# Dummy matmuls on TensorE to hold its clock up across the wait points between phases

A Trainium2 kernel in raw Bass, reviewed for correctness before it was run.

## The reference

~~~python
import numpy as np
import jax
import jax.numpy as jnp
def _softmax(x, axis=-1):
    return jax.nn.softmax(x, axis=axis)
def _gelu(x):
    return jax.nn.gelu(x, approximate=True)
def _silu(x):
    return jax.nn.silu(x)
def _sigmoid(x):
    return jax.nn.sigmoid(x)
def _layernorm(x, axis=-1, eps=1e-05):
    m = jnp.mean(x, axis=axis, keepdims=True)
    v = jnp.var(x, axis=axis, keepdims=True)
    return (x - m) / jnp.sqrt(v + eps)
def _scatter_add(tgt, idx, src, axis=0):
    return tgt.at[idx].add(src)
def _segment_sum(src, seg, n):
    return jax.ops.segment_sum(src, seg, n)
kernel_name = 'mk_gps_d1_gnn_r32_007abe'
def setup_inputs(seed: int=0):
    np.random.seed(seed)
    _w = jnp.asarray
    def _rec_inputs():
        import jax
        import jax.numpy as jnp
        _gk = jax.random.key(seed)
        x = -0.0002117 + 1 * jax.random.normal(jax.random.fold_in(_gk, 1), (3125, 256), jnp.float32)
        _s = jax.random.randint(jax.random.fold_in(_gk, 2), (25000,), 0, 3125, jnp.int32)
        _d = jax.random.randint(jax.random.fold_in(_gk, 3), (25000,), 0, 3125, jnp.int32)
        _loop = jnp.arange(3125, dtype=jnp.int32)
        src = jnp.concatenate([_s, _d, _loop])
        dst = jnp.concatenate([_d, _s, _loop])
        _o = jnp.argsort(dst, stable=True)
        src = src[_o]
        dst = dst[_o]
        return (x, src, dst)
    x, src, dst = _rec_inputs()
    def _L0_gnn_setup():
        import jax, jax.numpy as jnp
        import numpy as np
        N_NODES = 3125
        N_EDGES = 100000
        D = 256
        key = jax.random.key(seed)
        ks = jax.random.split(key, 6)
        x = jax.random.normal(ks[0], (N_NODES, D), dtype=jnp.float32)
        edge_src = jax.random.randint(ks[1], (N_EDGES,), 0, N_NODES, dtype=jnp.int32)
        edge_dst = jax.random.randint(ks[2], (N_EDGES,), 0, N_NODES, dtype=jnp.int32)
        w = jnp.ones((1,), dtype=jnp.float32) * 3.0
        W1 = jax.random.normal(ks[3], (64, D), dtype=jnp.float32) * 0.05
        W2 = jax.random.normal(ks[4], (32, 64), dtype=jnp.float32) * 0.1
        W3 = jax.random.normal(ks[5], (D, 32), dtype=jnp.float32) * 0.1
        return {'x': x, 'edge_src': edge_src, 'edge_dst': edge_dst, 'w': w, 'W1': W1, 'W2': W2, 'W3': W3}
    _L0_gnn_all = _L0_gnn_setup()
    _L0_gnn_in = {k: v for k, v in _L0_gnn_all.items() if k in ('w', 'W1', 'W2', 'W3')}
    del _L0_gnn_all
    def _L0_mix_setup():
        import jax, jax.numpy as jnp
        import numpy as np
        NUM_HEADS = 8
        key = jax.random.key(seed)
        ks = jax.random.split(key, 5)
        B, N, C = (8, 512, 256)
        x = jax.random.normal(ks[0], (B, N, C), dtype=jnp.float32)
        Wq = jax.random.normal(ks[1], (C, C), dtype=jnp.float32) * 0.02
        Wkv = jax.random.normal(ks[2], (2 * C, C), dtype=jnp.float32) * 0.02
        Wproj = jax.random.normal(ks[3], (C, C), dtype=jnp.float32) * 0.02
        bproj = jnp.zeros((C,), dtype=jnp.float32)
        return {'x': x, 'Wq': Wq, 'Wkv': Wkv, 'Wproj': Wproj, 'bproj': bproj}
    _L0_mix_all = _L0_mix_setup()
    _L0_mix_in = {k: v for k, v in _L0_mix_all.items() if k in ('Wq', 'Wkv', 'Wproj', 'bproj')}
    del _L0_mix_all
    def _L0_ffn_setup():
        import jax, jax.numpy as jnp
        import numpy as np
        NUM_EXPERTS = 8
        TOP_K = 2
        B, S, D = (8, 256, 256)
        def _moe(tokens, router_w, w1, b1, w2, b2):
            N = tokens.shape[0]
            E = router_w.shape[0]
            logits = tokens.astype(jnp.float32) @ router_w.astype(jnp.float32).T
            probs = jax.nn.softmax(logits, axis=-1)
            rw, re = jax.lax.top_k(probs, TOP_K)
            if TOP_K > 1:
                rw = rw / jnp.maximum(rw.sum(-1, keepdims=True), 1e-12)
            rw = rw.astype(tokens.dtype)
            combine = jnp.zeros((N, E), tokens.dtype).at[jnp.arange(N)[:, None], re].set(rw)
            out = tokens
            for e in range(E):
                h = jax.nn.gelu(tokens @ w1[e] + b1[e], approximate=False)
                y = h @ w2[e] + b2[e]
                out = out + combine[:, e:e + 1] * y
            return out
        key = jax.random.key(seed)
        ks = jax.random.split(key, 4)
        scale = 1.0 / np.sqrt(D).astype(np.float32)
        return {'input_embeddings': jax.random.normal(ks[0], (B, S, D), jnp.float32), 'router_w': jax.random.normal(ks[1], (NUM_EXPERTS, D), jnp.float32) * scale, 'w1': jax.random.normal(ks[2], (NUM_EXPERTS, D, D), jnp.float32) * scale, 'b1': jnp.zeros((NUM_EXPERTS, D), jnp.float32), 'w2': jax.random.normal(ks[3], (NUM_EXPERTS, D, D), jnp.float32) * scale, 'b2': jnp.zeros((NUM_EXPERTS, D), jnp.float32)}
    _L0_ffn_all = _L0_ffn_setup()
    _L0_ffn_in = {k: v for k, v in _L0_ffn_all.items() if k in ('router_w', 'w1', 'b1', 'w2', 'b2')}
    del _L0_ffn_all
    return {'x': x, 'src': src, 'dst': dst, 'L0_gnn_w': _L0_gnn_in['w'], 'L0_gnn_W1': _L0_gnn_in['W1'], 'L0_gnn_W2': _L0_gnn_in['W2'], 'L0_gnn_W3': _L0_gnn_in['W3'], 'L0_mix_Wq': _L0_mix_in['Wq'], 'L0_mix_Wkv': _L0_mix_in['Wkv'], 'L0_mix_Wproj': _L0_mix_in['Wproj'], 'L0_mix_bproj': _L0_mix_in['bproj'], 'L0_ffn_router_w': _L0_ffn_in['router_w'], 'L0_ffn_w1': _L0_ffn_in['w1'], 'L0_ffn_b1': _L0_ffn_in['b1'], 'L0_ffn_w2': _L0_ffn_in['w2'], 'L0_ffn_b2': _L0_ffn_in['b2']}
def reference(x, src, dst, L0_gnn_w, L0_gnn_W1, L0_gnn_W2, L0_gnn_W3, L0_mix_Wq, L0_mix_Wkv, L0_mix_Wproj, L0_mix_bproj, L0_ffn_router_w, L0_ffn_w1, L0_ffn_b1, L0_ffn_w2, L0_ffn_b2):
    import jax
    import jax.numpy as jnp
    def _L0_gnn_ref(x, edge_src, edge_dst, w, W1, W2, W3):
        import jax, jax.numpy as jnp
        import numpy as np
        N_NODES = 3125
        N_EDGES = 100000
        D = 256
        agg = jax.ops.segment_sum(x[edge_dst], edge_src, num_segments=N_NODES)
        y = agg + w * x
        h = jax.nn.relu(jnp.einsum('nd,hd->nh', y, W1))
        h = jax.nn.relu(jnp.einsum('nh,gh->ng', h, W2))
        h = jax.nn.relu(jnp.einsum('ng,og->no', h, W3))
        return h + x
    def _L0_mix_ref(x, Wq, Wkv, Wproj, bproj):
        import jax, jax.numpy as jnp
        import numpy as np
        NUM_HEADS = 8
        B, N, C = x.shape
        h = NUM_HEADS
        d = C // h
        q = jnp.einsum('bnc,oc->bno', x, Wq).reshape(B, N, h, d).transpose(0, 2, 1, 3)
        kv = jnp.einsum('bnc,oc->bno', x, Wkv).reshape(B, N, 2, h, d)
        k = kv[:, :, 0].transpose(0, 2, 1, 3)
        v = kv[:, :, 1].transpose(0, 2, 1, 3)
        q = jax.nn.elu(q) + 1.0
        k = jax.nn.elu(k) + 1.0
        k_sum = k.sum(axis=2)
        D_inv = 1.0 / jnp.maximum(jnp.einsum('bhnd,bhd->bhn', q, k_sum), 1e-06)
        context = jnp.einsum('bhnd,bhne->bhde', k, v)
        attn = jnp.einsum('bhnd,bhde->bhne', q, context) * D_inv[..., None]
        out = attn.transpose(0, 2, 1, 3).reshape(B, N, C)
        out = jnp.einsum('bnc,oc->bno', out, Wproj) + bproj
        return out
    def _L0_ffn_ref(input_embeddings, router_w, w1, b1, w2, b2):
        import jax, jax.numpy as jnp
        import numpy as np
        NUM_EXPERTS = 8
        TOP_K = 2
        B, S, D = (8, 256, 256)
        def _moe(tokens, router_w, w1, b1, w2, b2):
            N = tokens.shape[0]
            E = router_w.shape[0]
            logits = tokens.astype(jnp.float32) @ router_w.astype(jnp.float32).T
            probs = jax.nn.softmax(logits, axis=-1)
            rw, re = jax.lax.top_k(probs, TOP_K)
            if TOP_K > 1:
                rw = rw / jnp.maximum(rw.sum(-1, keepdims=True), 1e-12)
            rw = rw.astype(tokens.dtype)
            combine = jnp.zeros((N, E), tokens.dtype).at[jnp.arange(N)[:, None], re].set(rw)
            out = tokens
            for e in range(E):
                h = jax.nn.gelu(tokens @ w1[e] + b1[e], approximate=False)
                y = h @ w2[e] + b2[e]
                out = out + combine[:, e:e + 1] * y
            return out
        b, s, d = input_embeddings.shape
        tokens = input_embeddings.reshape(b * s, d)
        return _moe(tokens, router_w, w1, b1, w2, b2).reshape(b, s, d)
    xn = _layernorm(x, axis=-1)
    x = x + _L0_gnn_ref(xn, src, dst, L0_gnn_w, L0_gnn_W1, L0_gnn_W2, L0_gnn_W3) + _L0_mix_ref(xn[None], L0_mix_Wq, L0_mix_Wkv, L0_mix_Wproj, L0_mix_bproj)[0]
    x = x + _L0_ffn_ref(_layernorm(x, axis=-1)[None], L0_ffn_router_w, L0_ffn_w1, L0_ffn_b1, L0_ffn_w2, L0_ffn_b2)[0]
    return x
_drawn_inputs = setup_inputs
def setup_inputs(seed=0):
    import zlib
    import numpy as np
    out = dict(_drawn_inputs(seed))
    spreads = {'L0_mix_bproj': (0.0, 0.1), 'L0_ffn_b1': (0.0, 0.497), 'L0_ffn_b2': (0.0, 0.336)}
    factors = {'L0_mix_Wq': 8.0, 'L0_mix_Wkv': 8.0, 'L0_mix_Wproj': 8.0}
    for name, (base, spread) in spreads.items():
        noise = np.random.default_rng([zlib.crc32(name.encode()), seed]).standard_normal(out[name].shape)
        drawn = base * np.exp(spread * noise) if base else spread * noise
        out[name] = jnp.asarray(drawn.astype(out[name].dtype))
    for name, factor in factors.items():
        out[name] = (out[name] * factor).astype(out[name].dtype)
    return out
~~~

## The kernel before

This version passed the check below.

Parts that the change does not touch are left out, as marked.

~~~python
from contextlib import ExitStack
import concourse.bass as bass
import concourse.mybir as mybir
from concourse.alu_op_type import AluOpType as ALU
F32, F16, BF16 = mybir.dt.float32, mybir.dt.float16, mybir.dt.bfloat16
F32R = mybir.dt.float32r
I32, U32 = mybir.dt.int32, mybir.dt.uint32
ACT = mybir.ActivationFunctionType
AX_X = mybir.AxisListType.X
N, D = 3125, 256
NE = 53125
TP = 125
NT = N // TP
J = 5
G = NT // J
EC = NE // TP
P = 128
H1, H2 = 64, 32
NX = 8
HD = 32
NH = D // HD
EPS = 1e-5
MAGIC = 12582912.0
CB = 2 * TP
ROW = D + 5
W = 5
NG = N // W
NB = NG // TP
GT = TP // W
CODE = 16384
KW = 126
BLOCKS = [(0, 4), (4, 8), (8, 12), (12, 16), (16, 20), (20, 24), (24, 25)]
NBLK = len(BLOCKS)
HALF_TILES = 12
MC = 32
BETWEEN, EARLY = 1, 13
XB = 6
NCH = 2 * MC
CAP = P + N + 3
NULLS = MC - -(-N // P)
RR = NX * CAP + NULLS * P
NOWHERE = 4096.0
CTX0 = 128
assert NG == NB * TP and GT * W == TP and NE % TP == 0
def build(nc, a, out):
    ztab = nc.dram_tensor("ztab", (N, 3 * H1), BF16, kind="Internal").ap()
    codes = nc.dram_tensor("codes", (NE, 1), F32, kind="Internal").ap()
    xs = nc.dram_tensor("xs", (2 * RR, ROW), F32, kind="Internal").ap()
    with ExitStack() as ctx:
        def sb(name, shape, dt=F32):
            return ctx.enter_context(nc.sbuf_tensor(name, shape, dt))
        def sem(name):
            return ctx.enter_context(nc.semaphore(name))
        bank = [ctx.enter_context(nc.psum_tensor(f"bank{i}", [P, 512], F32)) for i in range(8)]
        agg = bank[0:3]
        lg_ps = bank[3]
        m0, m1, h0, h1 = bank[4:8]
        y0, y1, spare = bank[0:3]
        chunk_ps = (m0, m1)
        spread_ps, mix_ps = h0, h1
        den_ps = h0[0:TP, CB:CB + NH]
        by_token = [y0[0:TP, 0:D], y1[0:TP, 0:D], spare[0:TP, 0:D], y0[0:TP, D:2 * D], y1[0:TP, D:2 * D]]
        pos_ps = h1
        xt_ps, hid_ps, y_ps = (y0, y1), (m0, m1), (h0, h1)
        class Region:
            def __init__(self, name, words):
# ... lines 67 to 121 left out
        WROW = 4 * D + 2
# ... lines 123 to 157 left out
        same_head = sb("same_head", [P, P])
        zeros = sb("zeros", [P, 512], BF16)
        iota16 = sb("iota16", [P, P], BF16)
        iota_x = sb("iota_x", [TP, J, NX])
# ... lines 162 to 165 left out
        warm = sb("warm", [TP, 1])
        ones16 = sb("ones16", [P, P], BF16)
        before = sb("before", [TP, TP], BF16)
        token_of = sb("token_of", [TP, NT])
# ... lines 170 to 245 left out
        value_done, held_done, held_ready, turned, keys_done, spill_known = map(sem, (
            "value_done", "held_done", "held_ready", "turned", "keys_done", "spill_known"))
        pad_zeroed, wident_done, koh_done, loh_done, chunk_ready, adj_done = map(sem, (
            "pad_zeroed", "wident_done", "koh_done", "loh_done", "chunk_ready", "adj_done"))
        turned_in = [sem(f"turned_in{s}") for s in range(2)]
        summed, agg_ready = map(sem, ("summed", "agg_ready"))
# ... lines 252 to 258 left out
        g3_ready, x2_done, stats2_done, var2_done, std2_done, shift2_done, tk_done = map(sem, (
            "g3_ready", "x2_done", "stats2_done", "var2_done", "std2_done", "shift2_done", "tk_done"))
        t3_ready, tkT_done, lg_ready, lg_read, diff_done, ex_done, oh_done, pos_ready, pos_read = map(sem, (
            "t3_ready", "tkT_done", "lg_ready", "lg_read", "diff_done", "ex_done", "oh_done", "pos_ready", "pos_read"))
        slot_done, cum_done, cnt_ready, table_done = map(sem, (
            "slot_done", "cum_done", "cnt_ready", "table_done"))
        sent = [sem(f"sent{r2}") for r2 in range(2)]
        xch_in = [sem(f"xch_in{s}") for s in range(XB)]
        added = [sem(f"added{s}") for s in range(4)]
# ... lines 268 to 279 left out
        def h2_at(lo, hi, step=1):
            return h2T.rearrange("p (s n) -> p s n", n=TP)[:, lo:hi:step, :]
        def ps_at(ps, lo, hi, step=1):
            return ps[:, 0:4 * TP].rearrange("p (s n) -> p s n", n=TP)[:, lo:hi:step, :]
        def block_out(i):
            if i == NBLK - 1:
                return lg_ps[0:H1, 0:TP]
            half = i // 3
            return agg[i % 3][half * H1:(half + 1) * H1, 0:4 * TP]
        block = ctx.enter_context(nc.Block())
        @block.sync
        def _(sp):
# ... lines 292 to 340 left out
            for t in range(NT):
                sp.wait_ge(adj_done, NBLK * (t + 1))
                if t >= 2:
                    sp.wait_ge(summed, t - 1)
# ... lines 345 to 353 left out
            sp.wait_ge(nulls_stored, 64)
            sp.wait_ge(sent[0], NT * 16)
            for c in range(NCH):
                if c == MC:
                    sp.wait_ge(sent[1], NT * 16)
                load_chunk(c)
            for s in range(4):
                sp.wait_ge(added[s], NCH // 4 * 16)
        @block.gpsimd
        def _(pool):
# ... lines 364 to 366 left out
            nc.gpsimd.memset(ones[:], 1.0)
            nc.gpsimd.memset(zeros[:], 0.0)
            nc.gpsimd.memset(ones16[:], 1.0)
            for s in range(2):
                nc.gpsimd.memset(vb[:, s, :, P:P + 1], 1.0)
# ... lines 372 to 379 left out
            nc.gpsimd.iota(group_of[:], [[TP, NB]], base=0, channel_multiplier=1,
                           allow_small_or_imprecise_dtypes=True)
            nc.gpsimd.iota(group_dst[:], [[TP * W, NB]], base=0, channel_multiplier=W,
                           allow_small_or_imprecise_dtypes=True)
            nc.gpsimd.iota(iota16[:], [[1, P]], base=0, channel_multiplier=0,
                           allow_small_or_imprecise_dtypes=True)
            nc.gpsimd.iota(iota_x[:], [[0, J], [1, NX]], base=0, channel_multiplier=0,
                           allow_small_or_imprecise_dtypes=True).then_inc(iotas_set, 1)
            blocks = same_head[:].rearrange("p (b c) -> p b c", c=HD)
            nc.gpsimd.affine_select(out=blocks, in_=blocks, compare_op=ALU.is_ge, fill=0.0, base=0,
# ... lines 390 to 396 left out
            def set_tables():
# ... lines 398 to 400 left out
                nc.gpsimd.iota(token_of[:], [[TP, NT]], base=0, channel_multiplier=1,
                               allow_small_or_imprecise_dtypes=True).then_inc(rows_set, 1)
                nc.gpsimd.iota(base[:], [[RR, 2], [CAP, NX]], base=P, channel_multiplier=0,
                               allow_small_or_imprecise_dtypes=True)
                nc.gpsimd.iota(e_diff[:], [[1, NX], [-1, NX]], base=0, channel_multiplier=0,
                               allow_small_or_imprecise_dtypes=True)
                nc.gpsimd.iota(chunk_of[:], [[1, MC]], base=0, channel_multiplier=0,
                               allow_small_or_imprecise_dtypes=True)
                nc.gpsimd.iota(list_row[:, :, NX], [[RR, 2]], base=NX * CAP + NULLS * P - MC * P, channel_multiplier=0,
                               allow_small_or_imprecise_dtypes=True)
                nc.gpsimd.iota(chunk_row[:], [[P, MC]], base=0, channel_multiplier=0,
                               allow_small_or_imprecise_dtypes=True).then_inc(rows_set, 1)
                pool.wait_ge(rows_set, 4)
                nc.gpsimd.tensor_copy(rows[:, :, D], token_of[:]).then_inc(rows_set, 1)
# ... lines 415 to 487 left out
            def send(t, r2):
                nc.gpsimd.indirect_dma_start(xs, bass.IndirectOffsetOnAxis(slot_i[:, t, r2:r2 + 1], 0),
                                             rows[:, t, :], None).then_inc(sent[r2], 16)
            for g in range(G):
                pool.wait_ge(tk_done, (g + 1) * J)
# ... lines 493 to 514 left out
        def _(act):
# ... lines 516 to 522 left out
            def copy_transposed(t):
                act.wait_ge(t1_ready, t + 1)
                if t >= 2:
                    act.wait_ge(qv_ready, t - 1)
                nc.scalar.copy(xnT[:, t % 2, :, :], (m0, m1)[t % 2][:, 0:CB].rearrange("p (k n) -> p k n", k=2)
                               ).then_inc(t1_copied, 1)
            def read_projections(t):
# ... lines 530 to 554 left out
            def store_chunks(n):
                t, i = divmod(n, NBLK)
                lo, hi = BLOCKS[i]
                act.wait_ge(chunk_ready, n + 1)
# ... lines 559 to 564 left out
                nc.scalar.copy(to, chunk_ps[n % 2][:, 0:w * TP].rearrange("p (c t u) -> p c t u", c=w, t=NT)
                               ).then_inc(adj_done, 1)
            for t in range(-1, NT):
                if t == 0:
                    act.wait_ge(mout_ready, 1)
                    nc.scalar.copy(mout[:].rearrange("p c d -> p (c d)"), mix_ps[:]).then_inc(mout_done, 1)
                for i in range(NBLK):
                    if t + 1 < NT:
                        store_chunks(NBLK * (t + 1) + i)
            act.wait_ge(agg_ready, 1)
            for j in range(3):
                nc.scalar.activation(h1T[:, j * 4 * TP:(j + 1) * 4 * TP], agg[j][:, 0:4 * TP], ACT.Relu
                                     ).then_inc(h1_done, 1)
            nc.scalar.activation(h1T[0:H1, 3 * 4 * TP:3 * 4 * TP + TP], lg_ps[0:H1, 0:TP], ACT.Relu
                                 ).then_inc(h1_done, 1)
            act.wait_ge(ztab_stored, G * 16)
            act.wait_ge(g2_ready, 1)
            nc.scalar.activation(h2_at(0, 4)[0:64], ps_at(m0, 0, 4)[0:64], ACT.Relu)
            nc.scalar.activation(h2_at(0, 4, 2)[64:96], ps_at(m0, 0, 4, 2)[64:96], ACT.Relu).then_inc(h2_act, 1)
            act.wait_ge(g2_ready, 3)
            nc.scalar.activation(h2_at(4, 5)[0:64], ps_at(h0, 0, 1)[0:64], ACT.Relu)
# ... lines 586 to 594 left out
            def copy_tokens(g):
                if g >= 2:
                    act.wait_ge(lg_ready, g - 1)
                act.wait_ge(t3_ready, g + 1)
                for k, ps in enumerate((m0, m1)):
                    nc.scalar.copy(tkT[:, g % 2, k, 0:4 * TP], ps[:, 0:4 * TP]).then_inc(tkT_done, 1)
                nc.scalar.copy(tkT[:, g % 2, :, 4 * TP:5 * TP], h0[:, 0:CB].rearrange("p (k n) -> p k n", k=2)
                               ).then_inc(tkT_done, 1)
            token_scale(0)
            normalize_tokens(0)
# ... lines 605 to 635 left out
        def _(dve):
# ... lines 637 to 687 left out
            def find_rows():
                dve.wait_ge(iotas_set, 1)
                nc.vector.tensor_scalar(group_code[:], group_of[:], float(CODE), None, ALU.mult)
                dve.wait_ge(first_ready, 1)
                first = spare[0:TP, 0:TP].rearrange("p (a n) -> p a n", a=1).to_broadcast([TP, NB, TP])
                link(nc.vector.tensor_tensor(
                    cmpf, first, group_of[:].rearrange("p (b a) -> p b a", a=1).to_broadcast([TP, NB, TP]), ALU.is_lt))
# ... lines 695 to 723 left out
            def make_keys(second):
                if not second:
                    dve.wait_ge(held_ready, 1)
                    link(nc.vector.tensor_scalar(unheld[:], spare[:, 504:505], NE - 0.5, None, ALU.is_lt))
                    nc.vector.tensor_copy(spill[:], unheld[:]).then_inc(spill_known, 1)
                    link(nc.vector.tensor_scalar(unheld[:], unheld[:], 1.0e6, None, ALU.mult))
                lo, hi = (4 * TP, NG) if second else (0, 4 * TP)
                dve.wait_ge(turned, 2 if second else 1)
                n = hi - lo
                got = spare[:, 0:n]
                link(nc.vector.tensor_scalar(keyf[:, lo:hi], got, 1.0 / P, 0.5 / P - 0.5, ALU.mult, ALU.add))
                link(nc.vector.tensor_scalar(keyf[:, lo:hi], keyf[:, lo:hi], MAGIC, -MAGIC, ALU.add, ALU.add))
# ... lines 736 to 751 left out
            def key_onehots(t):
                if t >= 2:
                    dve.wait_ge(chunk_ready, NBLK * (t - 1))
                nc.vector.tensor_tensor(koh[:, t % 2, :, :].rearrange("p c (m u) -> p c m u", u=2), counting(KW),
                                        columns(keys, t, KW), ALU.is_equal).then_inc(koh_done, 1)
            def local_onehots(t):
                if t >= 2:
                    dve.wait_ge(chunk_ready, NBLK * (t - 1))
                nc.vector.tensor_tensor(loh[:, t % 2, :, :].rearrange("p c (m u) -> p c m u", u=2), counting(P),
                                        columns(locs, t, P), ALU.is_equal).then_inc(loh_done, 1)
# ... lines 762 to 809 left out
            dve.wait_ge(ctx_ready, 1)
            ctx_ps = lg_ps[:, CTX0:CTX0 + 2 * (P + 1)].rearrange("p (c n) -> p c n", c=2)
            for c in range(2):
                nc.vector.tensor_tensor(mctx[:, c, :], ctx_ps[:, c, 0:P], same_head[:], ALU.mult)
# ... lines 814 to 908 left out
            def choose(g):
                dve.wait_ge(lg_ready, g + 1)
                nc.vector.tensor_copy(lg[:].rearrange("p j x -> p (j x)"), lg_ps[0:TP, 0:J * NX]).then_inc(lg_read, 1)
                dve.wait_ge(lg_read, g + 1)
                for j in range(J):
                    last = nc.vector.max(top[:, j, :], lg[:, j, :])
# ... lines 915 to 958 left out
            dve.wait_ge(cnt_ready, 1)
            counts = lg_ps[0:1, 0:2 * NX].rearrange("p (r x) -> p r x", r=2)
            chain(nc.vector.tensor_copy(held_of[:], counts))
            nc.vector.tensor_tensor(list_row[:, :, 0:NX], held_of[:], base[0:1, :].rearrange("p (r x) -> p r x", r=2),
# ... lines 963 to 994 left out
            def copy_weights(c):
                e = dve.value_load(expert_i[0:1, c:c + 1], min_val=0, max_val=NX - 1)
                if c >= 3:
                    dve.wait_ge(y_ready, c - 2)
                nc.vector.tensor_copy(wc[:, c % 3, :].rearrange("p (a f) -> p a f", a=1), w_all[:, bass.ds(e, 1), :])
                nc.vector.tensor_copy(b2c[:, c % 3, :].rearrange("p (a f) -> p a f", a=1), b2all[:, bass.ds(e, 1), :]
                                      ).then_inc(w_copied, 1)
            def restore(c):
                s = c % XB
                dve.wait_ge(xt_ready, c + 1)
                nc.vector.tensor_scalar(xch[:, s, 0:D], xch[:, s, 0:D], xch[:, s, D + 3:D + 4], xch[:, s, D + 4:D + 5],
                                        ALU.mult, ALU.add).then_inc(restored, 1)
            def weigh_rows(c):
                s = c % XB
                dve.wait_ge(y_ready, c + 1)
                if c < MC:
                    dve.wait_ge(restored, c + 1)
                if c >= 4:
                    dve.wait_ge(added[c % 4], c // 4 * 16)
                nc.vector.tensor_copy(to_row[:, c:c + 1], xch[:, s, D:D + 1])
                if c < MC:
                    nc.vector.scalar_tensor_tensor(ys[:, c % 4, :], y_ps[c % 2][:, 0:D], xch[:, s, D + 1:D + 2],
                                                   xch[:, s, 0:D], ALU.mult, ALU.add).then_inc(ys_done, 1)
                else:
                    nc.vector.tensor_scalar(ys[:, c % 4, :], y_ps[c % 2][:, 0:D], xch[:, s, D + 2:D + 3], None,
                                            ALU.mult).then_inc(ys_done, 1)
            copy_weights(0)
            copy_weights(1)
            for c in range(NCH):
                if c + 2 < NCH:
                    copy_weights(c + 2)
                dve.wait_ge(xch_in[c % XB], (c // XB + 1) * 16)
                if c < MC:
                    restore(c)
                weigh_rows(c)
        @block.tensor
        def _(pe):
            def zero(ps, start):
                w = ps.shape[-1]
                return nc.tensor.matmul(ps, zeros[:, 0:ps.shape[0]], zeros[:, 0:w], start=start, stop=not start,
                                        skip_group_check=True)
            nctx = 2 * P + 2
            pe.wait_ge(pool_set, 1)
            def transpose(t):
                pe.wait_ge(xn_done, t + 1)
                if t >= 2:
                    pe.wait_ge(t1_copied, t - 1)
                for k in range(2):
                    last = nc.tensor.transpose((m0, m1)[t % 2][:, k * TP:(k + 1) * TP],
                                               xn[:, t % 2, k * P:(k + 1) * P], ident[0:TP, 0:TP])
                last.then_inc(t1_ready, 1)
            def project(t):
                s = t % 2
                pe.wait_ge(t1_copied, t + 1)
                if t == 0:
                    pe.wait_ge(z_in, 16)
                if t == 0:
                    pe.wait_ge(kv_in, 16)
                if t >= 2:
                    pe.wait_ge(z_copied, t - 1)
                    pe.wait_ge(k_read, t - 1)
                for k in range(2):
                    last = nc.tensor.matmul((y0, y1)[s][0:TP, 0:H1 + D], xnT[:, s, k, :], wzkv[:, k, 0:H1 + D],
                                            start=(k == 0), stop=(k == 1))
                last.then_inc(zk_ready, 1)
                if t == 0:
                    pe.wait_ge(q_in, 16)
                if t >= 2:
                    pe.wait_ge(q_read, t - 1)
                    pe.wait_ge(v_read, t - 1)
                for c in range(2):
                    for k in range(2):
                        nc.tensor.matmul((h0, h1)[s][:, c * TP:(c + 1) * TP], wq[:, k, c * P:(c + 1) * P],
                                         xnT[:, s, k, :], start=(k == 0), stop=(k == 1))
                for k in range(2):
                    last = nc.tensor.matmul((h0, h1)[s][0:TP, CB:CB + D], xnT[:, s, k, :], wzkv[:, k, H1 + D:H1 + 2 * D],
                                            start=(k == 0), stop=(k == 1))
                last.then_inc(qv_ready, 1)
            def context(t):
                s = t % 2
                pe.wait_ge(k_done, t + 1)
                pe.wait_ge(v_read, t + 1)
                for c in range(2):
                    last = nc.tensor.matmul(lg_ps[:, CTX0 + c * (P + 1):CTX0 + (c + 1) * (P + 1)],
                                            kb[:, s, c * P:(c + 1) * P], vb[:, s, c, :], start=False,
                                            stop=False, skip_group_check=True)
                last.then_inc(ctx_used, 1)
            zero(lg_ps[:, 0:CTX0 + nctx], True)
            transpose(0)
            for t in range(NT):
# ... lines 1085 to 1089 left out
                if t == 7:
                    pe.wait_ge(diag_done, 1)
                    nc.tensor.matmul(spare[0:TP, 0:TP], ones[:, 0:TP], diag, start=True, stop=True
                                     ).then_inc(first_ready, 1)
                if t == 17:
                    pe.wait_ge(row_done, 1)
                    pe.wait_ge(value_done, 1)
                    for b in range(4):
                        last = nc.tensor.transpose(spare[:, b * TP:(b + 1) * TP], value[:, b, :], ident[0:TP, 0:TP])
                    last.then_inc(turned, 1)
                if t == 18:
                    pe.wait_ge(held_done, 1)
                    nc.tensor.matmul(spare[:, 504:505], ones[:], held[:], start=True, stop=True
                                     ).then_inc(held_ready, 1)
                if t == 19:
                    pe.wait_ge(keys_done, 1)
                    nc.tensor.transpose(spare[:, 0:TP], value[:, 4, :], ident[0:TP, 0:TP]).then_inc(turned, 1)
            context(NT - 1)
            zero(lg_ps[:, CTX0:CTX0 + nctx], False).then_inc(ctx_ready, 1)
            def count_chunks(n):
                t, i = divmod(n, NBLK)
                lo, hi = BLOCKS[i]
                if i == 0:
                    pe.wait_ge(koh_done, t + 1)
                    pe.wait_ge(loh_done, t + 1)
                if n >= 2:
                    pe.wait_ge(adj_done, n - 1)
                for c in range(lo, hi):
                    last = nc.tensor.matmul(chunk_ps[n % 2][:, (c - lo) * TP:(c - lo + 1) * TP], loh[:, t % 2, c, :],
                                            koh[:, t % 2, c, 0:TP], start=True, stop=True)
                last.then_inc(chunk_ready, 1)
            def add_up(t, i):
                if i == 0:
                    pe.wait_ge(turned_in[t % 2], (t // 2 + 1) * 16)
                last = None
                for part in range(3):
                    for b in ((i, i + 3) if i < 3 else (NBLK - 1,)):
                        lo, hi = BLOCKS[b]
                        last = nc.tensor.matmul(block_out(b), zparts[:, t, part, :], adjT[0:TP, t % 2, lo:hi, 0:TP],
                                                start=False, stop=False, skip_group_check=True)
                if i == 3:
                    first, end = rows_of(t)
                    to = agg[(t % HALF_TILES) // 4][first:end, (t % 4) * TP:(t % 4 + 1) * TP] if t < NT - 1 else \
                        lg_ps[0:H1, 0:TP]
                    last = nc.tensor.matmul(to, z[:, t, :], wident[:], start=False, stop=False, skip_group_check=True)
                    last.then_inc(summed, 1)
            def denominators(t):
                for c in range(2):
                    last = nc.tensor.matmul(den_ps[:, 0:NH], qp_all[:, t, c * TP:(c + 1) * TP], ksum_of[:, c, :],
                                            start=(c == 0), stop=(c == 1))
                return last
            def spread(t):
                pe.wait_ge(widened, t + 1)
                if t >= 1:
                    pe.wait_ge(qn_done, t)
                for c in range(2):
                    last = nc.tensor.transpose(spread_ps[:, c * TP:(c + 1) * TP], wide[:, t % 2, c * P:(c + 1) * P],
                                               ident[0:TP, 0:TP])
                if t + 1 < NT:
                    last = denominators(t + 1)
                last.then_inc(den_spread, 1)
            def attend(t):
                pe.wait_ge(qn_done, t + 1)
                if t >= 1:
                    pe.wait_ge(mix_added, t)
                for c in range(2):
                    last = nc.tensor.matmul(mix_ps[0:TP, 0:D], qn[:, t % 2, c * TP:(c + 1) * TP], mout[:, c, :],
                                            start=(c == 0), stop=(c == 1))
                last.then_inc(mix_ready, 1)
            pe.wait_ge(pool_set, 2)
            pe.wait_ge(k_read, NT)
            pe.wait_ge(v_read, NT)
            pe.wait_ge(keys_done, 2)
            for ps in agg:
                zero(ps[:], True)
            pe.wait_ge(z_copied, NT)
            pe.wait_ge(q_read, NT)
            pe.wait_ge(zparts_done, G)
            pe.wait_ge(wident_done, 1)
            for t in range(-1, NT + 1):
                if t == 0:
                    pe.wait_ge(mix_in, 32)
                    pe.wait_ge(ctx_back, 1)
                    for c in range(2):
                        last = nc.tensor.matmul(mix_ps[:, c * D:(c + 1) * D], mout[:, 0, c * P:(c + 1) * P], wp[:, c, :],
                                                start=True, stop=True)
                    last.then_inc(mout_ready, 1)
                    pe.wait_ge(mout_done, 1)
                for i in range(NBLK):
                    if t + 1 < NT:
                        count_chunks(NBLK * (t + 1) + i)
                    if t == -1 and i == 3:
                        pe.wait_ge(ctx_masked, 1)
                        for c in range(2):
                            last = nc.tensor.transpose(mix_ps[:, c * P:(c + 1) * P], mctx[:, c, :], ident[:])
                        last.then_inc(ctx_turned, 1)
                    if t >= 1 and i < 4:
                        add_up(t - 1, i)
                    if t == -1 and i == 4:
                        pe.wait_ge(ctx_masked, 1)
                        denominators(0).then_inc(den_ready, 1)
                    if 0 <= t < NT and i == 4:
                        spread(t)
                    if t >= 1 and i == 6:
                        attend(t - 1)
            with pe.If(pe.value_load(spill[0:1, 0:1], min_val=0, max_val=1) > 0):
                with pe.Fori(0, EC) as c:
                    pe.wait_ge(spill_ready, c + 1)
                    for part in range(3):
                        for b, (lo, hi) in enumerate(BLOCKS):
                            last = nc.tensor.matmul(block_out(b), spill_rows[:, part, :], spill_rhs[:, lo * TP:hi * TP],
                                                    start=False, stop=False, skip_group_check=True)
                    last.then_inc(spill_summed, 1)
            for ps in agg:
                zero(ps[:, 0:4 * TP], False)
            zero(lg_ps[:, 0:TP], False).then_inc(agg_ready, 1)
            pe.wait_ge(mix_added, NT)
            pe.wait_ge(h1_done, 4)
            def graph2(ps, tiles, first):
                for t in tiles:
                    half, end = rows_of(t)
                    q, at = quad_of(t)
                    to = 1 if t == NT - 1 else at - first
                    last = nc.tensor.matmul(ps[q, to * TP:(to + 1) * TP], w2g[half:end, :],
                                            h1T[half:end, column(t):column(t) + TP], start=True, stop=True)
                last.then_inc(g2_ready, 1)
            graph2(m0, range(0, 10), 0)
            graph2(m1, range(12, 20), 4)
            graph2(h0, (10, 11, 24), 4)
            graph2(h1, range(20, 24), 8)
            def graph3(g):
                if g == 0:
                    pe.wait_ge(h2_act, 1)
                elif g == 1:
                    pe.wait_ge(h2_act, 2)
                    pe.wait_ge(h2_dve, 2)
                if g >= 1:
                    pe.wait_ge(x2_done, g * J)
                for j in range(J):
                    q, at = quad_of(g * J + j)
                    nc.tensor.matmul(by_token[j], h2T[q, at * TP:(at + 1) * TP], w3g[q, :],
                                     start=True, stop=True).then_inc(g3_ready, 1)
            def transpose_tokens(g):
                pe.wait_ge(tk_done, (g + 1) * J)
                if g >= 1:
                    pe.wait_ge(tkT_done, g * 3)
                for j in range(J):
                    for k in range(2):
                        ps = (m0, m1)[k][:, j * TP:(j + 1) * TP] if j < 4 else h0[:, k * TP:(k + 1) * TP]
                        last = nc.tensor.transpose(ps, xb[:, g * J + j, k * P:(k + 1) * P], ident[0:TP, 0:TP])
                last.then_inc(t3_ready, 1)
            def logits(g):
                pe.wait_ge(tkT_done, (g + 1) * 3)
                if g == 0:
                    pe.wait_ge(ffn_in, 16)
                else:
                    pe.wait_ge(lg_read, g)
                for j in range(J):
                    for k in range(2):
                        last = nc.tensor.matmul(lg_ps[0:TP, j * NX:(j + 1) * NX], tkT[:, g % 2, k, j * TP:(j + 1) * TP],
                                                rw[:, k, :], start=(k == 0), stop=(k == 1))
                last.then_inc(lg_ready, 1)
            def positions(g):
                pe.wait_ge(oh_done, g + 1)
                pe.wait_ge(cum_done, g + 1)
                if g >= 1:
                    pe.wait_ge(pos_read, g)
                n = 2 * NX
                nc.tensor.matmul(pos_ps[0:TP, 0:J * n], before[:], oh[:].rearrange("p j r x -> p (j r x)"),
                                 start=True, stop=False)
                for j in range(J - 1):
                    later = oh[:, j, :, :].rearrange("p (a r) x -> p a (r x)", a=1).to_broadcast([TP, J - 1 - j, n])
                    nc.tensor.matmul(pos_ps[0:TP, (j + 1) * n:J * n].rearrange("p (j n) -> p j n", n=n),
                                     ones16[0:TP, 0:TP], later, start=False, stop=False)
                nc.tensor.matmul(pos_ps[0:TP, 0:J * n].rearrange("p (j n) -> p j n", n=n), ones16[0:TP, 0:TP],
                                 cum[:].rearrange("p (a n) -> p a n", a=1).to_broadcast([TP, J, n]),
                                 start=False, stop=True).then_inc(pos_ready, 1)
            graph3(0)
            graph3(1)
            transpose_tokens(0)
            logits(0)
            for g in range(G):
                if g + 2 < G:
                    graph3(g + 2)
                if g + 1 < G:
                    transpose_tokens(g + 1)
                positions(g)
                if g + 1 < G:
                    logits(g + 1)
            pe.wait_ge(lg_read, G)
            nc.tensor.matmul(lg_ps[0:1, 0:2 * NX], ones16[0:TP, 0:1], cum[:], start=True, stop=False)
            for j in range(J):
                last = nc.tensor.matmul(lg_ps[0:1, 0:2 * NX], ones16[0:TP, 0:1],
                                        oh[:, j, :, :].rearrange("p r x -> p (r x)"), start=False, stop=(j == J - 1))
            last.then_inc(cnt_ready, 1)
            def turn_rows(c):
                pe.wait_ge(xch_in[c % XB], (c // XB + 1) * 16)
                if c >= 2:
                    pe.wait_ge(xT_done, c - 1)
                for k in range(2):
                    last = nc.tensor.transpose(xt_ps[c % 2][:, k * P:(k + 1) * P], xch[:, c % XB, k * P:(k + 1) * P],
                                               ident[:])
                last.then_inc(xt_ready, 1)
            def first_layer(c):
                pe.wait_ge(xT_done, c + 1)
                pe.wait_ge(w_copied, c + 1)
                if c >= 2:
                    pe.wait_ge(gelu_done, c - 1)
                for f in range(2):
                    for k in range(2):
                        last = nc.tensor.matmul(hid_ps[c % 2][:, f * P:(f + 1) * P],
                                                wc[:, c % 3, k * D + f * P:k * D + (f + 1) * P],
                                                xT[:, c % 2, k * P:(k + 1) * P], start=(k == 0), stop=(k == 1))
                last.then_inc(hid_ready, 1)
            def second_layer(c):
                pe.wait_ge(gelu_done, c + 1)
                if c >= 2:
                    pe.wait_ge(ys_done, c - 1)
                nc.tensor.matmul(y_ps[c % 2][:, 0:D], ones16[:], b2c[:, c % 3, :], start=True, stop=False)
                for f in range(2):
                    last = nc.tensor.matmul(y_ps[c % 2][:, 0:D], hT[:, c % 2, f * P:(f + 1) * P],
                                            wc[:, c % 3, (2 + f) * D:(3 + f) * D], start=False, stop=(f == 1))
                last.then_inc(y_ready, 1)
            pe.wait_ge(pos_read, G)
            pe.wait_ge(x2_done, G * J)
            pe.wait_ge(tkT_done, G * 3)
            turn_rows(0)
            turn_rows(1)
            first_layer(0)
            for c in range(NCH):
                if c + 2 < NCH:
                    turn_rows(c + 2)
                if c + 1 < NCH:
                    first_layer(c + 1)
                second_layer(c)
def kernel(**inputs):
    import numpy as np
    import concourse.bacc as bacc
    from concourse.bass_utils import run_bass_kernel_spmd
    g = {k: np.asarray(v) for k, v in inputs.items()}
    arrays = {
        "x": g["x"], "src": g["src"], "dst": g["dst"], "w": g["L0_gnn_w"],
        "W1T": g["L0_gnn_W1"].T, "W2T": g["L0_gnn_W2"].T, "W3T": g["L0_gnn_W3"].T,
        "WqT": g["L0_mix_Wq"].T, "WkvT": g["L0_mix_Wkv"].T, "WpT": g["L0_mix_Wproj"].T,
        "bp": g["L0_mix_bproj"], "rT": g["L0_ffn_router_w"].T,
        "w1": g["L0_ffn_w1"], "w2": g["L0_ffn_w2"], "b2": g["L0_ffn_b2"],
        "b1T": g["L0_ffn_b1"].reshape(NX * 2, P).T,
    }
    arrays = {k: np.ascontiguousarray(v) for k, v in arrays.items()}
    nc = bacc.Bacc("TRN2", target_bir_lowering=False, num_devices=1)
    a = {k: nc.dram_tensor(f"in_{k}", v.shape, mybir.dt.from_np(v.dtype), kind="ExternalInput").ap()
         for k, v in arrays.items()}
    out = nc.dram_tensor("out", (N, D), F32, kind="ExternalOutput").ap()
    build(nc, a, out)
    r = run_bass_kernel_spmd(nc, [{f"in_{k}": v for k, v in arrays.items()}], core_ids=[0])
    return r.results[0]["out"]
~~~

## The change

TensorE's clock drops when the engine sits idle, so the phases that follow a long wait start at half rate. The change adds a helper, `keep_clock`, that multiplies a constant matrix by zeros into a PSUM bank that is free at that moment. Batches of these are placed before the aggregation, before the second graph layer, around the third layer, transposes and logits, and before the expert loop. In the loop over g, waits that already guarded the banks are repeated earlier, a wait on `adj_done` is added before the second graph layer's batch, and a wait on the token scatter times the last batch to run shortly before the expert chunks arrive.

~~~diff
--- before.py
+++ after.py
@@ -1032,8 +1032,11 @@
             def zero(ps, start):
                 w = ps.shape[-1]
                 return nc.tensor.matmul(ps, zeros[:, 0:ps.shape[0]], zeros[:, 0:w], start=start, stop=not start,
                                         skip_group_check=True)
+            def keep_clock(ps, n):
+                for _ in range(n):
+                    nc.tensor.matmul(ps[:], ones16[:], zeros[:], start=True, stop=True)
             nctx = 2 * P + 2
             pe.wait_ge(pool_set, 1)
             def transpose(t):
                 pe.wait_ge(xn_done, t + 1)
@@ -1159,8 +1162,9 @@
             pe.wait_ge(pool_set, 2)
             pe.wait_ge(k_read, NT)
             pe.wait_ge(v_read, NT)
             pe.wait_ge(keys_done, 2)
+            keep_clock(spare, 6)
             for ps in agg:
                 zero(ps[:], True)
             pe.wait_ge(z_copied, NT)
             pe.wait_ge(q_read, NT)
@@ -1202,8 +1206,10 @@
                     last.then_inc(spill_summed, 1)
             for ps in agg:
                 zero(ps[:, 0:4 * TP], False)
             zero(lg_ps[:, 0:TP], False).then_inc(agg_ready, 1)
+            pe.wait_ge(adj_done, NBLK * NT)
+            keep_clock(m0, 8)
             pe.wait_ge(mix_added, NT)
             pe.wait_ge(h1_done, 4)
             def graph2(ps, tiles, first):
                 for t in tiles:
@@ -1264,18 +1270,25 @@
                 nc.tensor.matmul(pos_ps[0:TP, 0:J * n].rearrange("p (j n) -> p j n", n=n), ones16[0:TP, 0:TP],
                                  cum[:].rearrange("p (a n) -> p a n", a=1).to_broadcast([TP, J, n]),
                                  start=False, stop=True).then_inc(pos_ready, 1)
             graph3(0)
+            keep_clock(lg_ps, 7)
             graph3(1)
+            keep_clock(lg_ps, 14)
             transpose_tokens(0)
+            keep_clock(lg_ps, 4)
             logits(0)
             for g in range(G):
                 if g + 2 < G:
                     graph3(g + 2)
                 if g + 1 < G:
+                    pe.wait_ge(tkT_done, (g + 1) * 3)
+                    keep_clock(m0, 8)
                     transpose_tokens(g + 1)
                 positions(g)
                 if g + 1 < G:
+                    pe.wait_ge(lg_read, g + 1)
+                    keep_clock(lg_ps, 3)
                     logits(g + 1)
             pe.wait_ge(lg_read, G)
             nc.tensor.matmul(lg_ps[0:1, 0:2 * NX], ones16[0:TP, 0:1], cum[:], start=True, stop=False)
             for j in range(J):
@@ -1312,8 +1325,10 @@
                 last.then_inc(y_ready, 1)
             pe.wait_ge(pos_read, G)
             pe.wait_ge(x2_done, G * J)
             pe.wait_ge(tkT_done, G * 3)
+            pe.wait_ge(sent[0], (NT - 2) * 16)
+            keep_clock(m0, 18)
             turn_rows(0)
             turn_rows(1)
             first_layer(0)
             for c in range(NCH):
~~~

## The check

The check is the build for the chip, then a run in the instruction-level simulator with its race detector on. The run must end, and the outputs must be finite and agree with the reference within bounds. The ways it can end:

A. it passes
B. a data race: two accesses to the same memory (SBUF, PSUM or DRAM) that nothing orders, a PSUM bank conflict among them
C. a semaphore race: a wait that different increments can meet, or an increment or clear that is not ordered with a wait and can change what the wait sees
D. deadlock or hang: instructions wait on each other for ever, whether the build finds the cycle, the simulator stops, or the run times out
E. NaN or inf turns up in an output or on the way
F. wrong values: finite, but they differ from the reference by more than the check allows
G. a read of memory that was never written or still holds another tile's data, or an access out of bounds
H. the build refuses the kernel: no space, an operand or instruction that the hardware rules do not allow, or a check of the builder such as low-precision accumulation
I. the chip stops the program with an error

## The review, before the run

Operands of `nc.tensor.matmul(ps[:], ones16[:], zeros[:], start=True, stop=True)`: stationary [128,128] bf16, moving [128,512] bf16, output [128,512] fp32, which is exactly one bank. `zeros` is already used after `pool_set`. `ones16` is filled by the next Pool instruction shown, with no increment between the two, so the same wait covers it. Each dummy is a closed group and writes finite zeros.

**`keep_clock(spare, 6)`.** `spare` is bank 2, the same bank as `agg[2]`. The batch follows `keys_done` 2, `k_read` and `v_read`. The next instructions already overwrite all of bank 2 with `zero(ps[:], True)` under those same waits. No live data is lost and no accumulation group is open there. Safe.

**`keep_clock(m0, 8)` after `agg_ready`.** m0 is `chunk_ps[0]`, read by ACT in `store_chunks`, which increments `adj_done` once per block. The total is 7 * 25 = 175, and the new wait is `NBLK * NT` = 175. TensorE has already issued every `count_chunks`, so the wait is reachable. `graph2(m0, ...)` then overwrites in order. Safe.

**`keep_clock(lg_ps, 7/14/4)`.** These write all 512 columns of bank 3, wider than `logits` does.
- The aggregation for the last block was read by the fourth ACT activation, and `h1_done` 4 has been waited.
- The context columns from `CTX0` were read by DVE before `ctx_masked`, which TensorE waited on before `mctx` and `ksum_of` were used.
- No reader follows until `lg_ready`, and `logits` restarts its groups with `start=(k == 0)`.
- The earlier groups in this bank ran under `skip_group_check`. Columns 125–127 get no closing `zero`.

**Loop over g.** `pe.wait_ge(tkT_done, (g + 1) * 3)` matches the three ACT copies of m0, m1 and h0 per group. It is the wait `transpose_tokens(g + 1)` makes anyway. `pe.wait_ge(lg_read, g + 1)` is likewise the wait inside `logits(g + 1)`, and it follows `choose(g)`'s copy out of `lg_ps`. `positions(g)` accumulates in h1, which no dummy touches. There are no new cycles.

**`keep_clock(m0, 18)`.** Memory is safe: `tkT_done` G*3 = 15 means ACT has read m0 for the last time before the expert phase.

**`pe.wait_ge(sent[0], (NT - 2) * 16)`.** This deserves the least trust. `send` issues one indirect DMA per tile with `.then_inc(sent[r2], 16)`, so `sent[0]` receives 25 increments of 16, ending at 400. The new wait is at 23 * 16 = 368, in the middle of that series.

Each tile has its own `rows[:, t, :]` and slot column, so buffer reuse forces no send to finish before the next. No wait on an earlier send appears in the code shown, though part of the Pool body is left out. Several sends can therefore be in flight on one semaphore.

The Trainium skill's page "DMA: Bandwidth & Descriptors" says that a DMA's 16 increments come from engines that finish independently. It adds that with two DMAs in flight on one semaphore, an intermediate threshold can be met by the later one's increments. Here 368 may be 23 whole sends, or 22 whole sends and parts of the other three. The wait has no unique set of increments behind it.

Every other DMA wait visible here avoids this:
- `sp.wait_ge(sent[0], NT * 16)` and `ztab_stored, G * 16` take the full total.
- `xch_in`, `added` and `turned_in` are split per slot, with one transfer outstanding on each.

No dummy matmul consumes the scattered rows, so values stay right. A detector that judges the wait itself would still object. It passes only if the simulator treats one Pool queue as completing in order, or if the omitted Pool lines serialise the sends.

Deadlock at that wait: the sends depend on positions and slots that TensorE has already served, and SP needs all 400 before loading chunk 0. It is reachable.

Chances: A 0.29, B 0.04, C 0.59, D 0.02, E 0.01, F 0.01, G 0.01, H 0.02, I 0.01.

Forecast: C

## The result

The version failed with a semaphore race.

~~~text
SemaphoreRace: PE (I-8883) waits for semaphore $220 sent0 >= 368, which can be met by Pool (I-1466) (incremented it to 16), Pool (I-1469) (incremented it to 32), Pool (I-1472) (incremented it to 48), Pool (I-1475) (incremented it to 64), Pool (I-1478) (incremented it to 80), Pool (I-1486) (incremented it to 96), Pool (I-1489) (incremented it to 112), Pool (I-1492) (incremented it to 128), Pool (I-1495) (incremented it to 144), Pool (I-1498) (incremented it to 160), Pool (I-1506) (incremented it to 176), Pool (I-1509) (incremented it to 192), Pool (I-1512) (incremented it to 208), Pool (I-1515) (incremented it to 224), Pool (I-1518) (incremented it to 240), Pool (I-1526) (incremented it to 256), Pool (I-1529) (incremented it to 272), Pool (I-1532) (incremented it to 288), Pool (I-1535) (incremented it to 304), Pool (I-1538) (incremented it to 320), Pool (I-1546) (incremented it to 336), Pool (I-1549) (incremented it to 352), Pool (I-1552) (incremented it to 368) and also by Pool (I-1472) (incremented it to 48), Pool (I-1475) (incremented it to 64), Pool (I-1478) (incremented it to 80), Pool (I-1486) (incremented it to 96), Pool (I-1489) (incremented it to 112), Pool (I-1492) (incremented it to 128), Pool (I-1495) (incremented it to 144), Pool (I-1498) (incremented it to 160), Pool [cut]
~~~

## The repair

A later version passed the same check. Against the failing version:

~~~diff
--- before.py
+++ after.py
@@ -1320,20 +1320,20 @@
                     pe.wait_ge(ys_done, c - 1)
                 nc.tensor.matmul(y_ps[c % 2][:, 0:D], ones16[:], b2c[:, c % 3, :], start=True, stop=False)
                 for f in range(2):
                     last = nc.tensor.matmul(y_ps[c % 2][:, 0:D], hT[:, c % 2, f * P:(f + 1) * P],
                                             wc[:, c % 3, (2 + f) * D:(3 + f) * D], start=False, stop=(f == 1))
                 last.then_inc(y_ready, 1)
             pe.wait_ge(pos_read, G)
             pe.wait_ge(x2_done, G * J)
             pe.wait_ge(tkT_done, G * 3)
-            pe.wait_ge(sent[0], (NT - 2) * 16)
-            keep_clock(m0, 18)
+            pe.wait_ge(table_done, 1)
+            keep_clock(m0, 20)
             turn_rows(0)
             turn_rows(1)
             first_layer(0)
             for c in range(NCH):
                 if c + 2 < NCH:
                     turn_rows(c + 2)
                 if c + 1 < NCH:
                     first_layer(c + 1)
                 second_layer(c)
~~~

## Why

**Fault.** The added line is `pe.wait_ge(sent[0], (NT - 2) * 16)`. With `NT` = 25 its threshold is 23 * 16 = 368.

The increments come from `send(t, r2)`, where each indirect DMA carries `.then_inc(sent[r2], 16)`. The final total on `sent[0]` is 25 * 16 = 400, which is what `sp.wait_ge(sent[0], NT * 16)` waits for. The new wait therefore asks for 23 sends' worth of increments out of 25 and names no send.

**How the message follows.** The first set in the message runs from I-1466 (to 16) to I-1552 (to 368). That is 23 entries, the first 23 increments in code order. Their numbers fall in runs of five, five, five, five and three, which fits `G` groups of `J` = 5 tiles.

The second set begins at I-1472 (to 48), so it leaves out I-1466 and I-1469. Dropping two of 25 leaves exactly 23, and 23 * 16 is 368 again. The end of that list is cut. That it finishes with the last two sends is an inference from the count.

The checker thus holds that the two earliest sends may still be in flight while 23 later ones have completed. Nothing orders their completions. Each send reads its own `rows[:, t, :]` and its own column of `slot_i`, and the printed code shows no wait on an earlier send's completion, though the lines that call `send` are left out. Being issued from one Pool queue does not fix the order in which they finish.

A wait for all 400 does not have this defect, because only the complete set of increments can reach it. SP's full wait was already in the version that passed.

**Repair.** The line that removes the fault is the replacement of the wait by `pe.wait_ge(table_done, 1)`. TensorE no longer waits on a partial total of `sent[0]`. What remains on `sent[0]` in the printed code is SP's wait for the whole total.

This cures the cause, since the ambiguous wait is gone. It does not give TensorE a sound way to know that 23 particular sends have landed, and none is needed. The dummy matmuls read `ones16` and `zeros` and write `m0`. They are ordered against ACT's reads of `m0` by `pe.wait_ge(tkT_done, G * 3)`, which stays. In the printed code the scattered rows reach TensorE through `xch_in`, whose loads SP issues after its full wait on `sent[0]`, and from chunk `MC` on after its full wait on `sent[1]` too.

The change from `keep_clock(m0, 18)` to `keep_clock(m0, 20)` has nothing to do with the fault. It lengthens the dummy batch, whose start now hangs on a different event. The other `keep_clock` batches and their waits are the same in the failing and the passing version, so none of them was at fault under this check.

**Not settled.** The lines that increment `table_done` are left out, so its place in the kernel's order is not visible here. The passing run is the evidence that a wait for 1 on it is accepted and reachable. Whether the new starting point keeps the clock up as well as the old one is not shown. Deleting the `sent[0]` wait with no replacement should also pass, because no data depends on it: not run.

## On a chip

The Trainium skill's page "DMA: Bandwidth & Descriptors" says a DMA's engines finish independently and an intermediate semaphore value does not tell which bytes have landed, so on a chip this wait could also be met by varying mixes of finished and part-finished sends. By the printed code the results would not suffer, since no TensorE instruction after it relies on it for data: `m0` is guarded by `tkT_done` and the scattered rows by SP's full wait and `xch_in`. The harm would be a dummy batch that starts at a somewhat variable time; no chip run is shown.

## The review in hindsight

The review was right in letter and cause. The deciding step was to set the threshold beside the final total: "The new wait is at 23 * 16 = 368, in the middle of that series", against 25 increments ending at 400. It then asked whether anything makes one send finish before the next, and found separate rows and slot columns and no wait on an earlier send in the printed code.

It also compared the wait with other DMA waits in the printed code, which by its reading take a full total or use a semaphore per slot with one transfer outstanding. That singled out the new line. It kept the two questions apart: the values stay right, yet the wait itself has no unique set of increments.

The two ways out it left open, in-order completion on one Pool queue and serialising lines in the omitted code, are both closed by the message, which lists a second set without the first two sends. Its example of "22 whole sends and parts of the other three" differs from the tool's listing, which names whole sends, but the conclusion is the same.

## What to carry to other kernels

When a change adds a wait on a semaphore that several DMAs increment, compare the threshold with the total that all the DMAs which may have been issued by then add up to. A threshold below that total can be met by different sets of increments unless something orders the completions, and issue from one queue is not such an order. Wait for the full total, give each transfer in flight its own semaphore, or, where the wait guards no data, consider a different event altogether. This holds even where the wait is only for timing and guards no data, because the race detector judges the wait itself.
